# A change to a kernel

A Trainium2 kernel in raw Bass. Each change is traced through the code before it is run; then its result is given, and at the end why.

## The inputs

From the reference program:

~~~python
kernel_name = 'mk_vit_tower_d1_tok_img768_r4_075182'
~~~

The reference program's inputs, by name, type and shape:

~~~text
x: float32 [16, 3, 112, 112]
L0_tok_W_lin: float32 [192, 768]
L0_tok_b_lin: float32 [192]
L0_attn_Wqkv: float32 [576, 192]
L0_attn_Wp: float32 [192, 192]
L0_attn_bp: float32 [192]
L0_attn_w_q: float32 [12, 16]
L0_attn_w_k: float32 [12, 16]
L0_ffn_w_router: float32 [192, 8]
L0_ffn_wi: float32 [8, 192, 768]
L0_ffn_wo: float32 [8, 768, 192]
~~~

## The kernel

This version passes the check below. Parts that the changes do not touch are left out, as marked.

~~~python
from contextlib import ExitStack
import numpy as np
import concourse.bass as bass
from concourse import mybir
F32 = mybir.dt.float32
F32R = mybir.dt.float32r
BF16 = mybir.dt.bfloat16
ALU = mybir.AluOpType
ACT = mybir.ActivationFunctionType
AX = mybir.AxisListType
IMAGES, N_TOK, D = 16, 49, 192
PATCH = 768
KT = PATCH // 128
HEADS, HD = 12, 16
SCALE = float(HD) ** -0.5
EPS = 1e-5
E, F, CAP = 8, 768, 30
G, S = 8, 98
GH = G // 2
TH = GH * S
DA, DB = 128, 64
FT = F // 128
HS = GH * CAP
SLOTS = G * CAP
EC = E * CAP
NB = 12
B_COLS = 4 * N_TOK
A_COLS = 2 * B_COLS
QKV_J = DA + DB + DB + DB
QKV_W = 3 * QKV_J
SMALL = {}
def _place(name, width, at=[0]):
    SMALL[name] = (at[0], width)
    at[0] += width
# ... lines 35 to 41 left out
SMALL_FIRST = SMALL["wqk"][0] + SMALL["wqk"][1]
# ... lines 43 to 46 left out
_place("router_b", E)
_place("tri", S)
_place("ones", S)
_place("rank", GH * E)
_place("iota", CAP)
SMALL_W = sum(w for _, w in SMALL.values())
WO = F
WEXP = WO + FT * D
def build(nc, x_in, wtok_in, wqkv_in, small_in, wexp_in, wexp_b_in, out):
    ctx = ExitStack()
    with ctx:
        def sb(name, shape, dt=F32, scope=ctx):
            return scope.enter_context(nc.sbuf_tensor(name, shape, dt))
        def sem(name):
            return ctx.enter_context(nc.semaphore(name))
        ps = ctx.enter_context(nc.psum_tensor("ps", [128, 8, 512], F32))
        small = sb("small", [128, SMALL_W])
        def const(name, rows=128):
            at, w = SMALL[name]
            return small[0:rows, at:at + w]
        filler = sb("filler", [128, 512], BF16)
        tri = sb("tri", [S, S], BF16)
        ones = sb("ones", [S, S], BF16)
        blk = sb("blk", [128, 4, 128])
        h = sb("h", [S, G, D])
# ... lines 72 to 78 left out
        ACT_NORMS = (3, 4, 5)
# ... lines 80 to 110 left out
        def attention_tensors(half, names):
            return {n: sb(f"{n}{half}", [128, NB, N_TOK], F32, early) for n in names}
# ... lines 113 to 140 left out
        wqkv_loaded = sem("wqkv_loaded")
        tables_loaded = sem("tables_loaded")
        qkv_hi = sem("qkv_hi")
        qkv_lo = sem("qkv_lo")
        biased = sem("biased")
        cast_ready = sem("cast_ready")
        blk_ready = sem("blk_ready")
        tok_ready = sem("tok_ready")
# ... lines 149 to 160 left out
        proj_ready = {j: sem(f"{j}_ready") for j in "qkv"}
        proj_held = {j: sem(f"{j}_held") for j in "qkv"}
        att_logits = [sem(f"att_logits{a}") for a in (1, 2)]
        att_max = [sem(f"att_max{a}") for a in (1, 2)]
# ... lines 165 to 203 left out
        wo_loaded = [sem(f"wo_loaded{i}") for i in range(2)]
        wi_hi = sem("wi_hi")
        wi_lo = sem("wi_lo")
        wi_b_lo = sem("wi_b_lo")
        wo_hi = sem("wo_hi")
        wo_lo = sem("wo_lo")
        hid_psum = sem("hid_psum")
        hid_hi = sem("hid_hi")
# ... lines 212 to 218 left out
        block = ctx.enter_context(nc.Block())
        def blocks(bank):
            quads = ps[:, bank:bank + 2, :].rearrange("p b (h c) -> p (b h) c", h=2)[:, 0:NB // 4, 0:B_COLS]
            return quads.rearrange("p b (s n) -> p b s n", n=N_TOK)
        def a_blocks(bank):
            return ps[:, bank, :].rearrange("p (h c) -> p h c", h=2)[:, :, 0:B_COLS]
        def quads(t):
            return t.rearrange("p (b s) n -> p b s n", b=NB // 4)
        def spread(col):
            return col.rearrange("p (b s) -> p b s", b=NB // 4).unsqueeze(3).broadcast_to([128, NB // 4, 4, N_TOK])
        def normed(g, norm):
            p = norm * GH + g // 2
            by_act = [n in ACT_NORMS for n in range(p + 1)]
            return (xn_by_act, xn_by_dve)[not by_act[p]], 2 * (by_act.count(by_act[p]) - 1) + g % 2 + 1
        EMBED_BANK = 0
        TURN_BANK = 2
        PROJ_BANK = {"q": (4, 0), "k": (6, 6), "v": (4, 0)}
        LOGIT_BANK = ((2, 2), (6, 6))
        OUT_BANK = (4, 0)
        DISP_BANK = (4, 6, 2)
        Y_BANK = (6, 0)
        MIX_BANK = 2
        COMBT_BANK = (2, 6)
        COMB7T_BANK = 4
        def y_banks(e):
            bank = Y_BANK[e == E - 1]
            return ps[0:HS, bank:bank + 2, :]
        def dispatched(g, part):
            return ps[:, DISP_BANK[g % 3] + part, 0:2 * EC].rearrange("p (k e c) -> p k e c", k=2, e=E)
        def slots_of(t, g):
            return t[:, :, :, g * CAP:g * CAP + CAP]
        @block.sync
        def _(sp):
            half_k = KT // 2
            wtok_v = wtok_in.rearrange("p (k d) -> p k d", k=KT)
            x_v = x_in.rearrange("c p (k t) -> c p k t", k=KT)
            for k in (0, half_k):
                sp.dma_start(wtok[:, k:k + half_k, :], wtok_v[:, k:k + half_k, :]).then_inc(wtok_loaded[k // half_k], 16)
                sp.dma_start(x[:, 0, k:k + half_k], x_v[0, :, k:k + half_k]).then_inc(x_loaded[k // half_k], 16)
            sp.dma_start(small[:, 0:SMALL_FIRST], small_in[:, 0:SMALL_FIRST]).then_inc(small_loaded, 16)
            sp.dma_start(x[:, 1], x_v[1]).then_inc(x_loaded[2], 16)
            sp.dma_start(x[:, 2], x_v[2]).then_inc(x_loaded[3], 16)
            sp.dma_start(wqkv[:].rearrange("p k d -> p (k d)"), wqkv_in).then_inc(wqkv_loaded, 16)
            sp.dma_start(x[:, 3], x_v[3]).then_inc(x_loaded[4], 16)
            sp.dma_start(small[:, SMALL_FIRST:], small_in[:, SMALL_FIRST:]).then_inc(tables_loaded, 16)
            def load_in(e):
                sp.dma_start(raw[:, e % 2, 0:WO], wexp_in[e, :, 0:WO]).then_inc(wi_loaded[e % 2], 16)
                sp.dma_start(raw_b[:, e % 2, :], wexp_b_in[e]).then_inc(wi_loaded[e % 2], 16)
            def load_out(e):
                sp.dma_start(raw[:, e % 2, WO:WEXP], wexp_in[e, :, WO:WEXP]).then_inc(wo_loaded[e % 2], 16)
            def move_y(e):
                sp.wait_ge(y_held, e + 1)
                dst = y_all[CAP * (e % 4):CAP * (e % 4) + CAP, e // 4].rearrange("c (h g) d -> c h g d", h=2)
                for g in range(GH):
                    sp.dma_start(dst[:, :, g, :], y[g * CAP:g * CAP + CAP, e % 2]).then_inc(y_moved[e % 2], 16)
            for e in range(2):
                load_in(e)
                load_out(e)
            for e in range(2, E):
                sp.wait_ge(wi_hi, e - 1)
                sp.wait_ge(wi_lo, e - 1)
                sp.wait_ge(wi_b_lo, e - 1)
                load_in(e)
                sp.wait_ge(wo_hi, e - 1)
                sp.wait_ge(wo_lo, e - 1)
                load_out(e)
                if e >= 3:
                    move_y(e - 3)
            for e in range(E - 3, E - 1):
                move_y(e)
            for p in range(G // 2):
                sp.wait_ge(res_ready, p + 1)
                rows = out[2 * p * S:2 * (p + 1) * S, :].rearrange("(g s) d -> s g d", g=2)
                sp.dma_start(rows, res[:, 2 * p:2 * p + 2, :]).then_inc(stored, 16)
            sp.wait_ge(stored, 16 * (G // 2))
        @block.tensor
        def _(pe):
            def mm(o, a, b, first, last):
                return nc.tensor.matmul(o, a, b, start=first, stop=last)
            def mm3(o, a, b, first, last):
                mm(o, a[0], b[0], first, False)
                mm(o, a[0], b[1], False, False)
                return mm(o, a[1], b[0], False, last)
            def embed(g):
                if g > 0 and g % 2 == 0:
                    pe.wait_ge(x_loaded[g // 2 + 1], 16)
                if g >= 2:
                    pe.wait_ge(added, g - 1)
                for k in range(KT):
                    if g == 0 and k % (KT // 2) == 0:
                        pe.wait_ge(wtok_loaded[k // (KT // 2)], 16)
                        pe.wait_ge(x_loaded[k // (KT // 2)], 16)
                    last = mm(ps[0:S, EMBED_BANK + g % 2, 0:D], x[:, g // 2, k, (g % 2) * S:(g % 2) * S + S],
                              wtok[:, k, :], k == 0, k == KT - 1)
                last.then_inc(tok_ready, 1)
            def embed_parts(g):
                pe.wait_ge(x_part_lo, g // 2 - 1)
                pe.wait_ge(wtok_lo, 1)
                pe.wait_ge(added, g - 1)
                for k in range(KT):
                    last = mm3(ps[0:S, EMBED_BANK + g % 2, 0:D],
                               [p[:, g // 2 - 2, k, (g % 2) * S:(g % 2) * S + S] for p in x_part],
                               [p[:, k, :] for p in wtok_part], k == 0, k == KT - 1)
                last.then_inc(tok_ready, 1)
            def transposed(g, done):
                b = TURN_BANK + g % 2
                nc.tensor.transpose(ps[0:DA, b, 0:S], xn[:, g, 0:DA], const("ident", S)[:, 0:S])
                nc.tensor.transpose(ps[0:DB, b, 128:128 + S], xn[:, g, DA:D], const("ident", S)[:, 0:S]).then_inc(done, 1)
            def turn(g):
                pe.wait_ge(*normed(g, 0))
                if g in (4, 5):
                    pe.wait_ge(att_shift[0], 1)
                elif g >= 2:
                    pe.wait_ge(xnt_lo_ready, g - 1)
                transposed(g, tr_ready)
            def project(j, half):
                bank = PROJ_BANK[j][half]
                pe.wait_ge(xnt_lo_ready, GH * (half + 1))
                if (j, half) == ("q", 1):
                    pe.wait_ge(added, G)
                elif (j, half) == ("k", 1):
                    pe.wait_ge(att_shift[1], 1)
                elif j == "v":
                    pe.wait_ge(proj_held["q"], half + 1)
                n = "qkv".index(j)
                if half == 0:
                    pe.wait_ge(qkv_lo, 1 if j == "q" else 3)
                w0 = QKV_J * n
                t0 = TH * half
                def product(o, at, tokens, first, last):
                    hi, lo = (t[:, :, w0 + at:w0 + at + 128] for t in (wqkv_hi, wqkv_lo))
                    x_a, x_b = [t[:, tokens] for t in xnt_a], xnt_b[:, tokens]
                    mm3(o, (hi[:, 0, :], lo[:, 0, :]), x_a, first, False)
                    mm(o, hi[:, 1, :], x_b, False, False)
                    return mm(o, lo[:, 1, :], x_b, False, last)
                product(a_blocks(bank), 0, slice(t0, t0 + A_COLS), True, True)
                o = ps[:, bank + 1, 0:B_COLS]
                product(o, DA + DB, slice(t0, t0 + B_COLS), True, False)
                product(o, DA, slice(t0 + B_COLS, t0 + A_COLS), False, True).then_inc(proj_ready[j], 1)
            def logits(stage, half):
                bank = LOGIT_BANK[stage][half]
                if stage == 0:
                    pe.wait_ge(blk_ready, 4)
                    pe.wait_ge(xnt_lo_ready, GH * (half + 1))
                    pe.wait_ge(proj_held["q"], half + 1)
                    src = att[half]["q"]
                else:
                    pe.wait_ge(proj_held["k"], half + 1)
                    pe.wait_ge(kq_ready, half + 1)
                    src = att[half]["w"]
                src = src[:].rearrange("p s n -> p (s n)")
                mm(a_blocks(bank), blk[:, 2 * stage, :], src[:, 0:A_COLS], True, True)
                mm(ps[:, bank + 1, 0:B_COLS], blk[:, 2 * stage + 1, :], src[:, A_COLS:], True,
                   True).then_inc(att_logits[stage], 1)
            def fill(n, bank=7):
                for _ in range(n):
                    mm(ps[:, bank, :], filler[:, 0:128], filler[:], True, True)
            def acc(o, a, b, first, last):
                return nc.tensor.matmul(o, a, b, start=first, stop=last, skip_group_check=True)
            def out_operands(t, g):
                t = t[:].rearrange("p s n -> p (s n)")
                r, c = DB * (g // 2), A_COLS + g % 2 * S
                return t[:, g * S:g * S + S], t[r:r + DB, c:c + S], r
            def residual_q(half):
                bank = OUT_BANK[half]
                pe.wait_ge(proj_held["v"], half + 1)
                for g in range(GH):
                    q_a, q_b, r = out_operands(att[half]["q"], g)
                    o = ps[0:S, bank + g // 2, g % 2 * D:g % 2 * D + D]
                    acc(o[:, 0:DA], q_a, const("ident"), g % 2 == 0, False)
                    acc(o[:, DA:D], q_b, const("ident")[r:r + DB, r:r + DB], False, False)
            def attention_out(half):
                bank = OUT_BANK[half]
                pe.wait_ge(u_ready, half + 1)
                for g in range(GH):
                    o = ps[0:S, bank + g // 2, g % 2 * D:g % 2 * D + D]
                    u_a, u_b, r = out_operands(att[half]["w"], g)
                    acc(o, u_a, const("wp_a"), False, False)
                    last = acc(o, u_b, const("wp_b")[r:r + DB, :], False, g % 2 == 1)
                    if g % 2 == 1:
                        last.then_inc(attn_out, 1)
            def turn2(g):
                pe.wait_ge(*normed(g, 1))
                if g < 2:
                    pe.wait_ge(att_shift[0], 2)
                else:
                    pe.wait_ge(xn2t_ready, g - 1)
                transposed(g, tr2_ready)
            def router(p):
                for gg in (2 * p, 2 * p + 1):
                    pe.wait_ge(xn2t_ready, gg + 1)
                    at = gg % GH * E
                    o = ps[0:S, OUT_BANK[p // 2], at:at + E]
                    mm(o, xn2t_a[:, gg, :], const("router_a"), True, False)
                    last = mm(o, xn2t_b[:, gg, :], const("router_b", DB), False, True)
                last.then_inc(router_ready, 1)
            def cumulate(half):
                bank = OUT_BANK[half] + 1
                pe.wait_ge(first_ready, half + 1)
                mm(ps[0:S, bank, 0:GH * E], tri[:], chosen[:, half, 0, :], True, True)
                mm(ps[0:S, bank, GH * E:2 * GH * E], ones[:], chosen[:, half, 0, :], True, False)
                pe.wait_ge(choice_ready, half + 1)
                mm(ps[0:S, bank, GH * E:2 * GH * E], tri[:], chosen[:, half, 1, :], False, True).then_inc(cum_ready, 1)
            def dispatch(g):
                pe.wait_ge(x_lo_ready, g // 2 + 1)
# ... lines 424 to 436 left out
            def turn_comb(half):
# ... lines 438 to 441 left out
                for q in range(4):
                    g = GH * half + q
                    b = COMBT_BANK[half] + q // 2
                    for s in range(2):
                        c = (q % 2 * 2 + s) * 128
                        rows = (HS, HS - CAP)[s]
                        last = nc.tensor.transpose(ps[0:rows, b, c:c + S], comb[:, g, s * HS:s * HS + rows],
                                                   const("ident", S)[:, 0:S])
                last.then_inc(combT_psum, 1)
            def turn_comb7():
                pe.wait_ge(comb7_ready, 2)
                for g in range(G):
                    last = nc.tensor.transpose(ps[0:HS, COMB7T_BANK + g // GH, g % GH * 128:g % GH * 128 + S],
                                               comb7[:, g // GH, g % GH * HS:g % GH * HS + HS], const("ident", S)[:, 0:S])
                last.then_inc(comb7T_psum, 1)
            def expert_in(e, pairs=range(FT // 2)):
                pe.wait_ge(wi_hi, e + 1)
                pe.wait_ge(wi_lo, e + 1)
                pe.wait_ge(wi_b_lo, e + 1)
                buf = e % 2
                for pair in pairs:
                    for t in range(2):
                        f = 2 * pair + t
                        o = ps[:, 3 * buf + pair, t * SLOTS:t * SLOTS + SLOTS]
                        mm3(o, [w[buf][:, p, f * 128:f * 128 + 128] for p in range(2)], [p[:, 0, e, :] for p in ei], True, False)
                        mm(o, w_b[buf][:, f * 128:f * 128 + 128], ei[0][:, 1, e, :], False, False)
                        last = mm(o, w_b[buf][:, f * 128:f * 128 + 128], ei[1][:, 1, e, :], False, True)
                    last.then_inc(hid_psum, 1)
            def expert_out(e, buf):
                pe.wait_ge(wo_hi, e + 1)
                pe.wait_ge(wo_lo, e + 1)
                pe.wait_ge(hid_hi, 3 * (e + 1))
                pe.wait_ge(hid_lo, 3 * (e + 1))
                for half in range(2):
                    bank = ps[0:HS, Y_BANK[e == E - 1] + half, 0:2 * D]
                    for f in range(FT):
                        cols = slice(half * HS, half * HS + HS)
                        wo = w[buf][:, :, WO + f * D:WO + f * D + D]
                        acc(bank.rearrange("p (h d) -> p h d", h=2), h_hi[buf][:, f, cols], wo, f == 0, False)
                        last = acc(bank[:, 0:D], h_lo[buf][:, f, cols], wo[:, 0, :], False, f == FT - 1)
                last.then_inc(y_psum, 1)
            def mixed(g):
                return ps[0:S, MIX_BANK + g // 2, g % 2 * 256:g % 2 * 256 + D]
            pe.wait_ge(filler_ready, 1)
            fill(8)
            embed(0)
            embed(1)
            embed(2)
            embed(3)
            pe.wait_ge(small_loaded, 16)
            turn(0)
            turn(1)
            embed_parts(4)
            turn(2)
            turn(3)
            embed_parts(5)
            project("q", 0)
            project("k", 0)
            logits(0, 0)
            embed_parts(6)
            embed_parts(7)
            turn(4)
            turn(5)
            project("v", 0)
            turn(6)
            turn(7)
            logits(1, 0)
            residual_q(0)
            project("q", 1)
            project("k", 1)
            logits(0, 1)
            project("v", 1)
            pe.wait_ge(tables_loaded, 16)
            attention_out(0)
            residual_q(1)
            logits(1, 1)
            pe.wait_ge(att_shift[1], 2)
            fill(3)
            pe.wait_ge(att_exp[1], 2)
            fill(5)
            turn2(0)
            turn2(1)
            fill(2)
            attention_out(1)
            turn2(2)
            turn2(3)
            router(0)
            router(1)
            fill(4)
            turn2(4)
            turn2(5)
            turn2(6)
            turn2(7)
            router(2)
            router(3)
            fill(3)
            pe.wait_ge(cast_ready, 2)
            cumulate(0)
            fill(6, 7)
            dispatch(0)
            pe.wait_ge(route_shift, 2)
            fill(1, 0)
            dispatch(1)
            fill(3, 0)
            cumulate(1)
            fill(2, 0)
            dispatch(2)
            fill(1, 0)
            dispatch(3)
            dispatch(4)
            dispatch(5)
            dispatch(6)
            dispatch(7)
            turn_comb(0)
            pe.wait_ge(ei_hi_ready, G)
            pe.wait_ge(ei_lo_ready[0], GH)
            pe.wait_ge(ei_lo_ready[1], GH)
            expert_in(0, (0,))
            turn_comb7()
            expert_in(0, (1,))
            turn_comb(1)
            pe.wait_ge(combT_ready, 1)
# ... lines 564 to 592 left out
        def _(act):
            def copy_turned(g, ready, to_a, to_b, bank, done, count):
                act.wait_ge(ready, count)
                nc.scalar.activation(to_a, ps[0:DA, bank, 0:S], ACT.Copy)
                nc.scalar.activation(to_b, ps[0:DB, bank, 128:128 + S], ACT.Copy).then_inc(done, 1)
            def hold(j, half):
                bank = PROJ_BANK[j][half]
                act.wait_ge(proj_ready[j], half + 1)
                nc.scalar.activation(quads(att[half][j][:]), blocks(bank), ACT.Copy).then_inc(proj_held[j], 1)
            def att_exps(stage, half):
                act.wait_ge(att_shift[stage], half + 1)
                e = att[half]["e"]
                nc.scalar.activation(e[:], e[:], ACT.Exp).then_inc(att_exp[stage], 1)
            def turned1(g):
                bank, cols = TURN_BANK + g % 2, slice(g * S, g * S + S)
                act.wait_ge(tr_ready, g + 1)
                nc.scalar.activation(xnt_a[0][:, cols], ps[0:DA, bank, 0:S], ACT.Copy)
                nc.scalar.activation(xnt_b[0:DB, cols], ps[0:DB, bank, 128:128 + S], ACT.Copy).then_inc(xnt_hi_ready, 1)
            def split_wtok():
                for half_k in range(2):
                    act.wait_ge(wtok_loaded[half_k], 16)
                nc.scalar.activation(wtok_part[0][:], wtok[:], ACT.Copy).then_inc(wtok_hi, 1)
            def split_patches(c):
                act.wait_ge(x_loaded[c + 1], 16)
                nc.scalar.activation(x_part[0][:, c - 2], x[:, c], ACT.Copy).then_inc(x_part_hi, 1)
            def split_qkv(j):
                cols = slice(QKV_J * j, QKV_J * j + QKV_J)
                nc.scalar.activation(wqkv_hi[:, :, cols], wqkv[:, :, cols], ACT.Copy).then_inc(qkv_hi, 1)
            def turned2(g):
                copy_turned(g, tr2_ready, xn2t_a[:, g, :], xn2t_b[:, g, :], TURN_BANK + g % 2, xn2t_ready, g + 1)
            def norm_apply(p):
                act.wait_ge(ln_bias_ready, p - ACT_NORMS[0] + 1)
                for i in range(2):
                    g = 2 * (p % GH) + i
                    nc.scalar.activation(xn[:, g, :], h[:, g, :], ACT.Identity, bias=ln_bias[:, g:g + 1],
                                         scale=rstd[:, g:g + 1]).then_inc(xn_by_act, 1)
            def split_x(p):
                act.wait_ge(*normed(2 * p + 1, 1))
                gs = slice(2 * p, 2 * p + 2)
                nc.scalar.activation(x_hi[:, gs, 0:D], xn[:, gs, :], ACT.Copy)
                nc.scalar.activation(x_hi[:, gs, D:], xn[:, gs, DA:], ACT.Copy).then_inc(x_hi_ready, 1)
            def route_exps(half):
                act.wait_ge(route_shift, half + 1)
                gs = slice(GH * half, GH * half + GH)
                nc.scalar.activation(ex[:, gs, :], shifted[:, gs, :], ACT.Exp).then_inc(route_exp, 1)
            def slots_hi(g):
                act.wait_ge(ei_hi_psum, g + 1)
                nc.scalar.activation(slots_of(ei[0], g), dispatched(g, 0), ACT.Copy).then_inc(ei_hi_ready, 1)
            def slots_lo(g):
                act.wait_ge(ei_lo_psum, g + 1)
                nc.scalar.activation(slots_of(ei[1], g), dispatched(g, 1), ACT.Copy).then_inc(ei_lo_ready[0], 1)
            def split_in(e):
                act.wait_ge(wi_loaded[e % 2], 2 * 16 * (e // 2 + 1))
                if e >= 2:
                    act.wait_ge(hid_psum, 3 * (e - 1))
                nc.scalar.activation(w_b[e % 2][0:DB, :], raw_b[:, e % 2, :], ACT.Copy)
                nc.scalar.activation(w[e % 2][:, 0, 0:WO], raw[:, e % 2, 0:WO], ACT.Copy).then_inc(wi_hi, 1)
            def split_out(e):
                act.wait_ge(wo_loaded[e % 2], 16 * (e // 2 + 1))
                if e >= 2:
                    act.wait_ge(y_psum, e - 1)
                nc.scalar.activation(w[e % 2][:, 0, WO:WEXP], raw[:, e % 2, WO:WEXP], ACT.Copy).then_inc(wo_hi, 1)
            def hidden_hi(e, pairs=range(FT // 2)):
                for pair in pairs:
                    act.wait_ge(hid_psum, 3 * e + pair + 1)
                    if e >= 2 and pair == 0:
                        act.wait_ge(y_psum, e - 1)
                    nc.scalar.activation(h_hi[e % 2][:, 2 * pair:2 * pair + 2, :],
                                         ps[:, 3 * (e % 2) + pair, 0:2 * SLOTS].rearrange("p (t s) -> p t s", t=2),
                                         ACT.Relu).then_inc(hid_hi, 1)
            def turned_comb(half):
                act.wait_ge(combT_psum, half + 1)
                for s in range(2):
                    rows = (HS, HS - CAP)[s]
                    src = ps[0:rows, COMBT_BANK[half]:COMBT_BANK[half] + 2, :]
                    src = src.rearrange("p b (g e s) -> p b g e s", g=2, e=2)[:, :, :, s, 0:S]
                    dst = combT[0:rows, GH * half:GH * half + GH, s, :].rearrange("p (b g) s -> p b g s", b=2)
                    last = nc.scalar.activation(dst, src, ACT.Copy)
                last.then_inc(combT_ready, 1)
            def turned_comb7():
                act.wait_ge(comb7T_psum, 1)
                src = ps[0:HS, COMB7T_BANK:COMB7T_BANK + 2, :].rearrange("p b (g s) -> p b g s", g=GH)[:, :, :, 0:S]
                nc.scalar.activation(comb7T[:].rearrange("p (b g) s -> p b g s", b=2), src, ACT.Copy)\
                    .then_inc(comb7T_ready, 1)
            def low_y(e):
                act.wait_ge(y_psum, e + 1)
                if e >= 1:
                    act.wait_ge(y_held, e)
                nc.scalar.activation(y_low[:], y_banks(e)[:, :, D:2 * D], ACT.Copy).then_inc(y_low_held, 1)
            split_wtok()
            split_patches(2)
            act.wait_ge(wqkv_loaded, 16)
            for j in range(3):
                split_qkv(j)
            turned1(0)
            turned1(1)
            split_patches(3)
            turned1(2)
            turned1(3)
            hold("q", 0)
            hold("k", 0)
            att_exps(0, 0)
            turned1(4)
            turned1(5)
            norm_apply(3)
            hold("v", 0)
            turned1(6)
            turned1(7)
            split_in(0)
            att_exps(1, 0)
            split_out(0)
            hold("q", 1)
            hold("k", 1)
            att_exps(0, 1)
            hold("v", 1)
            split_in(1)
            att_exps(1, 1)
            norm_apply(4)
            turned2(0)
            turned2(1)
            split_x(0)
            norm_apply(5)
            split_x(1)
            turned2(2)
            turned2(3)
            turned2(4)
            turned2(5)
            route_exps(0)
            turned2(6)
            turned2(7)
            split_x(2)
            split_x(3)
            route_exps(1)
            for g in range(4):
                slots_hi(g)
                slots_lo(g)
            for g in range(4, 8):
                slots_hi(g)
            turned_comb(0)
            hidden_hi(0, (0,))
            turned_comb7()
            hidden_hi(0, (1,))
            turned_comb(1)
            hidden_hi(0, (2,))
            for e in range(E - 1):
                if e + 2 < E:
                    split_in(e + 2)
                hidden_hi(e + 1)
                split_out(e + 1)
                low_y(e)
            low_y(E - 1)
        @block.vector
        def _(dve):
            def norm_stats(p):
                g0 = 2 * (p % GH)
                for i in range(2):
                    (embedded, attended)[p // GH](g0 + i)
                for i in range(2):
                    dve.wait_ge(added, 2 * p + i + 1)
                    nc.vector.bn_stats(stats[:, g0 + i, :], h[:, g0 + i, :]).then_inc(ln_stats, 1)
                for i in range(2):
                    dve.wait_ge(ln_stats, 2 * p + i + 1)
                    nc.vector.bn_aggr(moments[:, g0 + i, :], stats[:, g0 + i, :]).then_inc(ln_moments, 1)
            def norm_apply(p):
                dve.wait_ge(ln_rstd, p + 1)
                for i in range(2):
                    g = 2 * (p % GH) + i
                    nc.vector.tensor_scalar(xn[:, g, :], h[:, g, :], moments[:, g, 0:1], rstd[:, g:g + 1],
                                            ALU.subtract, ALU.mult).then_inc(xn_by_dve, 1)
            def turned1(g):
                bank, cols = TURN_BANK + g % 2, slice(g * S, g * S + S)
                dve.wait_ge(xnt_hi_ready, g + 1)
                nc.vector.tensor_tensor(xnt_a[1][:, cols], ps[0:DA, bank, 0:S], xnt_a[0][:, cols].bitcast(F32), ALU.subtract)
                nc.vector.tensor_tensor(xnt_b[DB:128, cols], ps[0:DB, bank, 128:128 + S], xnt_b[0:DB, cols].bitcast(F32),
                                        ALU.subtract).then_inc(xnt_lo_ready, 1)
            def embedded(g):
                dve.wait_ge(tok_ready, g + 1)
                nc.vector.tensor_tensor(h[:, g, :], ps[0:S, EMBED_BANK + g % 2, 0:D], const("bias", S), ALU.add).then_inc(added, 1)
            def attended(g):
                dve.wait_ge(attn_out, g // 2 + 1)
                dve.wait_ge(biased, g // 2 + 1)
                bank = OUT_BANK[g // GH] + g % GH // 2
                nc.vector.tensor_tensor(h[:, g, :], ps[0:S, bank, g % 2 * D:g % 2 * D + D], h[:, g, :],
                                        ALU.add).then_inc(added, 1)
            def col(half, stage, n):
                return acol[:, half, stage, n, :]
            def softmax_shift(stage, half):
                lg, e = blocks(LOGIT_BANK[stage][half]), att[half]["e"]
                dve.wait_ge(att_logits[stage], half + 1)
                nc.vector.tensor_reduce(col(half, stage, 0).rearrange("p (b s) -> p b s", b=NB // 4), lg, AX.X,
                                        ALU.max).then_inc(att_max[stage], 1)
                dve.wait_ge(att_max[stage], half + 1)
                if stage == 1:
                    dve.wait_ge(att_weighted[0], half + 1)
                nc.vector.tensor_tensor(quads(e[:]), lg, spread(col(half, stage, 0)), ALU.subtract)\
                    .then_inc(att_shift[stage], 1)
            def softmax_sum(stage, half):
                dve.wait_ge(att_exp[stage], half + 1)
                nc.vector.tensor_reduce(col(half, stage, 1), att[half]["e"][:], AX.X, ALU.add).then_inc(att_sum[stage], 1)
                dve.wait_ge(att_sum[stage], half + 1)
                nc.vector.reciprocal(col(half, stage, 3), col(half, stage, 1)).then_inc(att_rsum[stage], 1)
            def softmax_mean(stage, half):
                dve.wait_ge(att_weighted[stage], half + 1)
                nc.vector.tensor_reduce(col(half, stage, 2), att[half]["w"][:], AX.X, ALU.add).then_inc(att_wsum[stage], 1)
                dve.wait_ge(att_wsum[stage], half + 1)
                dve.wait_ge(att_rsum[stage], half + 1)
                nc.vector.tensor_tensor(col(half, stage, 4), col(half, stage, 2), col(half, stage, 3), ALU.mult)\
                    .then_inc(att_glob[stage], 1)
                dve.wait_ge(att_glob[stage], half + 1)
                src, done = (("k", kq_ready), ("v", u_ready))[stage]
                dve.wait_ge(proj_held[src], half + 1)
                nc.vector.tensor_tensor(quads(att[half]["w"][:]), quads(att[half][src][:]),
                                        spread(col(half, stage, 4)), ALU.mult).then_inc(done, 1)
            steps = [0]
            def step(ins):
                steps[0] += 1
                ins.then_inc(route_step, 1)
                dve.wait_ge(route_step, steps[0])
            def per_group(c):
                return c.unsqueeze(2).broadcast_to([S, GH, E])
            def route_shifts(half):
                gs = slice(GH * half, GH * half + GH)
                lg = ps[0:S, OUT_BANK[half], 0:GH * E].rearrange("p (g e) -> p g e", g=GH)
                dve.wait_ge(router_ready, 2 * (half + 1))
                step(nc.vector.tensor_reduce(cols[:, half, 0, :], lg, AX.X, ALU.max))
                nc.vector.tensor_tensor(shifted[:, gs, :], lg, per_group(cols[:, half, 0, :]), ALU.subtract)\
                    .then_inc(route_shift, 1)
            def flat(t):
                return t.rearrange("p g e -> p (g e)")
            def route_first(half):
                gs = slice(GH * half, GH * half + GH)
                rank = const("rank", S)
                rank3 = rank.rearrange("p (g e) -> p g e", g=GH)
                first = chosen[:, half, 0, :].rearrange("p (g e) -> p g e", g=GH)
                dve.wait_ge(route_exp, half + 1)
                step(nc.vector.scalar_tensor_tensor(flat(ranked[:, gs, :]), flat(ex[:, gs, :]), 1.0, rank, ALU.is_ge, ALU.mult))
                step(nc.vector.tensor_reduce(cols[:, half, 3, :], ranked[:, gs, :], AX.X, ALU.max))
                nc.vector.tensor_tensor(first, rank3, per_group(cols[:, half, 3, :]), ALU.is_equal).then_inc(first_ready, 1)
                nc.vector.tensor_reduce(cols[:, half, 1, :], ex[:, gs, :], AX.X, ALU.add)
            def route_second(half):
                gs = slice(GH * half, GH * half + GH)
                rank3 = const("rank", S).rearrange("p (g e) -> p g e", g=GH)
                second = chosen[:, half, 1, :].rearrange("p (g e) -> p g e", g=GH)
                dve.wait_ge(first_ready, half + 1)
# ... lines 837 to 844 left out
            def route_slots(half):
                dve.wait_ge(choice_ready, half + 1)
                dve.wait_ge(cum_ready, half + 1)
                cum = ps[0:S, OUT_BANK[half] + 1, 0:2 * GH * E]
                nc.vector.tensor_tensor(slot2[:, half].rearrange("p c n -> p (c n)"), chosen[:, half].rearrange("p c n -> p (c n)"),
                                        cum, ALU.mult).then_inc(cum_used, 1)
                dve.wait_ge(cum_used, half + 1)
                nc.vector.tensor_tensor(slot[:, half, :], slot2[:, half, 0, :], slot2[:, half, 1, :], ALU.add).then_inc(slot_ready, 1)
            def one_hot(p):
                half, n = p // 2, 2 * E
                if p % 2 == 0:
                    dve.wait_ge(slot_ready, half + 1)
                at = p % 2 * n
                nc.vector.tensor_tensor(
                    disp[:, 2 * p:2 * p + 2, :].rearrange("p g (e c) -> p (g e) c", e=E),
                    slot[:, half, at:at + n].unsqueeze(2).broadcast_to([S, n, CAP]),
                    const("iota", S).unsqueeze(1).broadcast_to([S, n, CAP]), ALU.is_equal).then_inc(disp_ready, 1)
            def slots_lo(g):
                dve.wait_ge(ei_lo_psum, g + 1)
                nc.vector.tensor_copy(slots_of(ei[1], g), dispatched(g, 1)).then_inc(ei_lo_ready[1], 1)
            def hidden_lo(e):
                for pair in range(FT // 2):
                    dve.wait_ge(hid_hi, 3 * e + pair + 1)
                    if e >= 2 and pair == 0:
                        dve.wait_ge(y_psum, e - 1)
                    nc.vector.scalar_tensor_tensor(
                        h_lo[e % 2][:, 2 * pair:2 * pair + 2, :].rearrange("p t s -> p (t s)"),
                        ps[:, 3 * (e % 2) + pair, 0:2 * SLOTS], 0.0,
                        h_hi[e % 2][:, 2 * pair:2 * pair + 2, :].rearrange("p t s -> p (t s)").bitcast(F32),
                        ALU.max, ALU.subtract).then_inc(hid_lo, 1)
            def split_patches(c):
                dve.wait_ge(x_part_hi, c - 1)
                nc.vector.tensor_tensor(x_part[1][:, c - 2], x[:, c], x_part[0][:, c - 2].bitcast(F32),
                                        ALU.subtract).then_inc(x_part_lo, 1)
            def split_in_b(e):
                dve.wait_ge(wi_hi, e + 1)
                nc.vector.tensor_tensor(w_b[e % 2][DB:128, :], raw_b[:, e % 2, :], w_b[e % 2][0:DB, :].bitcast(F32),
                                        ALU.subtract).then_inc(wi_b_lo, 1)
            def hold_y(e):
                dve.wait_ge(y_low_held, e + 1)
                if e >= 2:
                    dve.wait_ge(y_moved[e % 2], 16 * GH * (e // 2))
                nc.vector.tensor_tensor(y[:, e % 2], y_banks(e)[:, :, 0:D], y_low[:], ALU.add).then_inc(y_held, 1)
            nc.vector.memset(filler[:], 1.0).then_inc(filler_ready, 1)
            dve.wait_ge(small_loaded, 16)
            at = SMALL["wqk"][0]
            for j in range(4):
                nc.vector.tensor_scalar(blk[:, j, :], const("mask"), small[:, at + j:at + j + 1], SCALE, ALU.mult,
                                        ALU.mult).then_inc(blk_ready, 1)
            norm_stats(0)
            split_patches(2)
            norm_apply(0)
            norm_stats(1)
            turned1(0)
            turned1(1)
            norm_apply(1)
            turned1(2)
            turned1(3)
            norm_stats(2)
            split_patches(3)
            norm_apply(2)
            softmax_shift(0, 0)
            softmax_sum(0, 0)
            norm_stats(3)
            turned1(4)
            turned1(5)
            softmax_mean(0, 0)
            turned1(6)
            turned1(7)
            softmax_shift(1, 0)
            split_in_b(0)
            softmax_sum(1, 0)
            softmax_mean(1, 0)
            softmax_shift(0, 1)
            softmax_sum(0, 1)
            softmax_mean(0, 1)
            norm_stats(4)
            softmax_shift(1, 1)
            norm_stats(5)
            softmax_sum(1, 1)
            softmax_mean(1, 1)
            dve.wait_ge(tables_loaded, 16)
            nc.vector.tensor_copy(tri[:], const("tri", S)).then_inc(cast_ready, 1)
            nc.vector.tensor_copy(ones[:], const("ones", S)).then_inc(cast_ready, 1)
            norm_stats(6)
            norm_stats(7)
            norm_apply(6)
            route_shifts(0)
            norm_apply(7)
            route_first(0)
            route_second(0)
            route_shifts(1)
            route_slots(0)
            one_hot(0)
            route_first(1)
            route_second(1)
            one_hot(1)
            route_slots(1)
            one_hot(2)
            one_hot(3)
            for g in range(4, 8):
                slots_lo(g)
            split_in_b(1)
            hidden_lo(0)
            for e in range(E):
                if e + 2 < E:
                    split_in_b(e + 2)
                if e + 1 < E:
                    hidden_lo(e + 1)
                hold_y(e)
            for p in range(4):
                dve.wait_ge(mix_psum, p + 1)
                nc.vector.tensor_tensor(res[:, 2 * p:2 * p + 2, :],
                                        ps[0:S, MIX_BANK + p, :].rearrange("p (g d) -> p g d", g=2)[:, :, 0:D],
                                        h[:, 2 * p:2 * p + 2, :], ALU.add).then_inc(res_ready, 1)
        @block.gpsimd
        def _(pool):
            def inverse_std(p):
                gs = slice(2 * (p % GH), 2 * (p % GH) + 2)
                pool.wait_ge(ln_moments, 2 * p + 2)
                nc.gpsimd.tensor_tensor(var[:, gs], moments[:, gs, 1], const("eps", S), ALU.add).then_inc(ln_var, 1)
                if p in ACT_NORMS:
                    nc.gpsimd.tensor_tensor(minus_mean[:, gs], moments[:, gs, 0], const("minus", S), ALU.mult).then_inc(ln_minus, 1)
                pool.wait_ge(ln_var, p + 1)
                nc.gpsimd.tensor_tensor(rstd[:, gs], var[:, gs], const("power", S), ALU.pow).then_inc(ln_rstd, 1)
                if p in ACT_NORMS:
                    pool.wait_ge(ln_minus, p - ACT_NORMS[0] + 1)
                    pool.wait_ge(ln_rstd, p + 1)
                    nc.gpsimd.tensor_tensor(ln_bias[:, gs], minus_mean[:, gs], rstd[:, gs], ALU.mult).then_inc(ln_bias_ready, 1)
            def weigh(stage, half):
                pool.wait_ge(att_exp[stage], half + 1)
                src = "qk"[stage]
                pool.wait_ge(proj_held[src], half + 1)
                if stage == 1:
                    pool.wait_ge(att_logits[1], half + 1)
                nc.gpsimd.tensor_tensor(att[half]["w"][:], att[half]["e"][:], att[half][src][:], ALU.mult)\
                    .then_inc(att_weighted[stage], 1)
            def split_qkv(j):
                cols = slice(QKV_J * j, QKV_J * j + QKV_J)
                pool.wait_ge(qkv_hi, j + 1)
                nc.gpsimd.tensor_tensor(wqkv_lo[:, :, cols], wqkv[:, :, cols], wqkv_hi[:, :, cols].bitcast(F32),
                                        ALU.subtract).then_inc(qkv_lo, 1)
            def bias(p):
                pool.wait_ge(*normed(2 * p + 1, 0))
                gs = slice(2 * p, 2 * p + 2)
                nc.gpsimd.tensor_tensor(h[:, gs, :], h[:, gs, :], const("bp", S).unsqueeze(1).broadcast_to([S, 2, D]),
                                        ALU.add).then_inc(biased, 1)
            def split(e, hi, done, a, b):
                pool.wait_ge(hi, e + 1)
                nc.gpsimd.tensor_tensor(w[e % 2][:, 1, a:b], raw[:, e % 2, a:b], w[e % 2][:, 0, a:b].bitcast(F32),
                                        ALU.subtract).then_inc(done, 1)
            def split_in(e):
                split(e, wi_hi, wi_lo, 0, WO)
            def split_out(e):
                split(e, wo_hi, wo_lo, WO, WEXP)
            def split_x(p):
                pool.wait_ge(x_hi_ready, p + 1)
                gs = slice(2 * p, 2 * p + 2)
                nc.gpsimd.tensor_tensor(x_lo[:, gs, 0:D], xn[:, gs, :], x_hi[:, gs, 0:D].bitcast(F32), ALU.subtract)
                nc.gpsimd.tensor_tensor(x_lo[:, gs, D:], xn[:, gs, DA:], x_hi[:, gs, D:].bitcast(F32), ALU.subtract)\
                    .then_inc(x_lo_ready, 1)
            def gates(half):
                gs = slice(GH * half, GH * half + GH)
                n = GH * E
                pool.wait_ge(rsum_ready, half + 1)
                pool.wait_ge(choice_ready, half + 1)
                nc.gpsimd.tensor_tensor(gate[:, half, 0, :], chosen[:, half, 0, :], chosen[:, half, 1, :], ALU.add)\
                    .then_inc(gate_step, 1)
                nc.gpsimd.tensor_tensor(gate[:, half, 1, :].rearrange("p (g e) -> p g e", g=GH), ex[:, gs, :],
                                        cols[:, half, 2, :].unsqueeze(2).broadcast_to([S, GH, E]), ALU.mult)\
                    .then_inc(gate_step, 1)
                pool.wait_ge(gate_step, 3 * half + 2)
                nc.gpsimd.tensor_tensor(gate[:, half, 2, :], gate[:, half, 0, :], gate[:, half, 1, :], ALU.mult)\
                    .then_inc(gate_step, 1)
                pool.wait_ge(gate_step, 3 * half + 3)
                pool.wait_ge(disp_ready, 2 * half + 2)
                nc.gpsimd.tensor_tensor(comb[:, gs, :].rearrange("p g (e c) -> p (g e) c", e=E),
                                        disp[:, gs, :].rearrange("p g (e c) -> p (g e) c", e=E).bitcast(F32),
                                        gate[:, half, 2, :].unsqueeze(2).broadcast_to([S, n, CAP]), ALU.mult)\
                    .then_inc(comb_ready, 1)
                own = comb7[:, half, :].rearrange("p (g n) -> p g n", g=GH)[:, :, 0:CAP]
                last_gate = gate[:, half, 2, :].rearrange("p (g e) -> p g e", g=GH)[:, :, E - 1:E]
                nc.gpsimd.tensor_tensor(own, disp[:, gs, EC - CAP:EC].bitcast(F32), last_gate.broadcast_to([S, GH, CAP]),
                                        ALU.mult).then_inc(comb7_ready, 1)
            nc.gpsimd.memset(comb7[:], 0.0).then_inc(comb7_zero, 1)
            pool.wait_ge(comb7_zero, 1)
            pool.wait_ge(small_loaded, 16)
            pool.wait_ge(wtok_hi, 1)
            nc.gpsimd.tensor_tensor(wtok_part[1][:], wtok[:], wtok_part[0][:].bitcast(F32), ALU.subtract).then_inc(wtok_lo, 1)
            inverse_std(0)
            split_qkv(0)
            inverse_std(1)
            split_qkv(1)
            split_qkv(2)
            inverse_std(2)
            pool.wait_ge(tables_loaded, 16)
            bias(0)
            bias(1)
            weigh(0, 0)
            inverse_std(3)
            bias(2)
            weigh(1, 0)
            bias(3)
            split_in(0)
            weigh(0, 1)
            split_out(0)
            inverse_std(4)
            weigh(1, 1)
            inverse_std(5)
            split_x(0)
            inverse_std(6)
            inverse_std(7)
            split_x(1)
            split_in(1)
            split_x(2)
            split_x(3)
            gates(0)
            gates(1)
            for e in range(E - 1):
                if e + 2 < E:
                    split_in(e + 2)
                split_out(e + 1)
def kernel(**inputs):
    import concourse.bacc as _bacc
    from concourse.bass_utils import run_bass_kernel_spmd as _run
    a = {k: np.asarray(v) for k, v in inputs.items()}
    f32 = np.float32
    xi = a["x"].reshape(IMAGES, 3, 7, 16, 7, 16).transpose(3, 5, 1, 0, 2, 4).reshape(KT, 128, 4, 2 * S)
    xi = np.ascontiguousarray(xi.transpose(2, 1, 0, 3)).reshape(4, 128, KT * 2 * S)
    wt = np.ascontiguousarray(a["L0_tok_W_lin"].T.reshape(KT, 128, D).transpose(1, 0, 2)).reshape(128, KT * D)
    wq = a["L0_attn_Wqkv"].T
    wqkv = np.zeros((128, 2, QKV_W), f32)
    for k, rows in enumerate((slice(0, DA), slice(DA, D))):
        n = rows.stop - rows.start
        for j in range(3):
            at = QKV_J * j
            wqkv[:n, k, at:at + DA] = wq[rows, D * j:D * j + DA]
            wqkv[:n, k, at + DA + DB:at + DA + 2 * DB] = wq[rows, D * j + DA:D * j + D]
    wqkv[DB:, 1] = wqkv[:DB, 1]
    small = np.zeros((128, SMALL_W), f32)
    def put(name, value):
        at, w = SMALL[name]
        value = np.asarray(value)
        small[:value.shape[0], at:at + w] = value
    put("bias", np.broadcast_to(a["L0_tok_b_lin"], (128, D)))
    head = np.arange(128) // HD
    put("bp", np.broadcast_to(a["L0_attn_bp"], (128, D)))
    put("mask", (head[:, None] == head[None, :]).astype(f32))
    wqv, wkv = a["L0_attn_w_q"].reshape(D), a["L0_attn_w_k"].reshape(D)
    put("wqk", np.stack([wqv[:DA], np.tile(wqv[DA:], 2), wkv[:DA], np.tile(wkv[DA:], 2)], axis=1))
    put("ident", np.eye(128, dtype=f32))
# ... lines 1096 to 1099 left out
    put("router_b", a["L0_ffn_w_router"][DA:])
    put("tri", np.triu(np.ones((S, S), f32)))
    put("ones", np.ones((S, S), f32))
    put("rank", np.broadcast_to(np.tile(E - np.arange(E, dtype=f32), GH), (S, GH * E)))
    put("iota", np.broadcast_to(np.arange(1, CAP + 1, dtype=f32), (S, CAP)))
# ... lines 1105 to 1115 left out
    args = [nc.dram_tensor(k, v.shape, F32, kind="ExternalInput").ap() for k, v in arrays.items()]
    out = nc.dram_tensor("out_0_dram", (IMAGES * N_TOK, D), F32, kind="ExternalOutput").ap()
# ... lines 1118 to 1121 left out
~~~

## The check

Each version is built for the chip and then run in the instruction-level simulator with its race detector on. The run must end, and the outputs must be finite and agree with the reference within bounds. A version can fail by a data race, a semaphore race, a deadlock, NaN or inf, wrong values, a read of memory that it has not written, or a refusal by the build. The simulator fills memory that was never written with NaN and refuses most reads of bytes that still belong to an earlier tile. The race detector takes semaphore waits and drains, with what follows from them, as order. Queue order serves between TensorE's matmuls and transposes, except in the row-tile case below; on another engine it does not order a compute instruction's write after an earlier compute instruction's read, whatever the distance. It also counts as data races, when nothing orders them, two engines on one PSUM bank and 32-partition quadrant, reads included; two matmuls from different row tiles of one tiling mode into one bank and quadrant; and two Pool instructions in which different Q7 cores both read or both write the same 16 partitions, the cores being counted from each operand's start partition. A wait on an engine's compute instruction covers its earlier compute instructions. Most reads of SBUF or PSUM bytes last written under another tensor's name are refused, padding included.

## Change 1, to the kernel above

~~~diff
--- before.py
+++ after.py
@@ -503,18 +503,21 @@
             turn(4)
             turn(5)
             project("v", 0)
+            pe.wait_ge(proj_held["k"], 1)
+            fill(5)
             turn(6)
             turn(7)
+            residual_q(0)
             logits(1, 0)
-            residual_q(0)
             project("q", 1)
+            fill(4)
+            logits(0, 1)
             project("k", 1)
-            logits(0, 1)
             project("v", 1)
             pe.wait_ge(tables_loaded, 16)
             attention_out(0)
+            logits(1, 1)
             residual_q(1)
-            logits(1, 1)
             pe.wait_ge(att_shift[1], 2)
             fill(3)
             pe.wait_ge(att_exp[1], 2)
@@ -689,6 +692,7 @@
             split_patches(3)
             turned1(2)
             turned1(3)
+            split_in(0)
             hold("q", 0)
             hold("k", 0)
             att_exps(0, 0)
@@ -698,12 +702,14 @@
             hold("v", 0)
             turned1(6)
             turned1(7)
-            split_in(0)
             att_exps(1, 0)
+            hold("q", 1)
             split_out(0)
-            hold("q", 1)
+            act.wait_ge(tables_loaded, 16)
+            nc.scalar.activation(tri[:], const("tri", S), ACT.Copy).then_inc(cast_ready, 1)
+            nc.scalar.activation(ones[:], const("ones", S), ACT.Copy).then_inc(cast_ready, 1)
+            att_exps(0, 1)
             hold("k", 1)
-            att_exps(0, 1)
             hold("v", 1)
             split_in(1)
             att_exps(1, 1)
@@ -900,22 +906,22 @@
             norm_apply(1)
             turned1(2)
             turned1(3)
+            split_patches(3)
             norm_stats(2)
-            split_patches(3)
             norm_apply(2)
+            split_in_b(0)
             softmax_shift(0, 0)
+            norm_stats(3)
             softmax_sum(0, 0)
-            norm_stats(3)
             turned1(4)
             turned1(5)
             softmax_mean(0, 0)
             turned1(6)
             turned1(7)
             softmax_shift(1, 0)
-            split_in_b(0)
             softmax_sum(1, 0)
+            softmax_shift(0, 1)
             softmax_mean(1, 0)
-            softmax_shift(0, 1)
             softmax_sum(0, 1)
             softmax_mean(0, 1)
             norm_stats(4)
@@ -924,8 +930,6 @@
             softmax_sum(1, 1)
             softmax_mean(1, 1)
             dve.wait_ge(tables_loaded, 16)
-            nc.vector.tensor_copy(tri[:], const("tri", S)).then_inc(cast_ready, 1)
-            nc.vector.tensor_copy(ones[:], const("ones", S)).then_inc(cast_ready, 1)
             norm_stats(6)
             norm_stats(7)
             norm_apply(6)
@@ -1045,8 +1049,8 @@
             bias(2)
             weigh(1, 0)
             bias(3)
+            weigh(0, 1)
             split_in(0)
-            weigh(0, 1)
             split_out(0)
             inverse_std(4)
             weigh(1, 1)
~~~

### Trace

1. The diff in order.
   - PE: adds `pe.wait_ge(proj_held["k"], 1)` and `fill(5)` (bank 7) after `project("v", 0)`.
   - PE: `residual_q(0)` (banks 4, 5) goes before `logits(1, 0)` (banks 6, 7). `fill(4)` (bank 7) follows `project("q", 1)` (banks 0, 1). `logits(0, 1)` (banks 2, 3) precedes `project("k", 1)` (banks 6, 7). `logits(1, 1)` precedes `residual_q(1)`.
   - ACT: `split_in(0)` goes before `hold("q", 0)`; `hold("q", 1)` before `split_out(0)`; the tri/ones casts arrive; `att_exps(0, 1)` goes before `hold("k", 1)`.
   - DVE: `split_patches(3)`, `split_in_b(0)`, `norm_stats(3)` and `softmax_shift(0, 1)` move earlier; the casts leave.
   - Pool: `weigh(0, 1)` goes before `split_in(0)`.

2. Does `fill(5)` hit a live bank 7? Its last data there is k of half 0, written by `project("k", 0)` and read by `hold("k", 0)`. The new wait `proj_held["k"] >= 1` orders that read before the fill. The later `logits(1, 0)` write is a TensorE instruction. This place closes.

3. `residual_q(0)` waits `proj_held["v"] >= 1`, so banks 4 and 5 have been drained by `hold("v", 0)`, and ACT held q earlier, so that wait covers q. It starts its groups with `g % 2 == 0` per bank, and nothing else writes banks 4 and 5 before `attention_out(0)`. Closed.

4. `fill(4)` defaults to `bank=7` and writes `ps[:, 7, :]`, all 512 columns on 128 partitions. What is live there? `logits(1, 0)` uses `LOGIT_BANK[1][0]` = 6 and writes `ps[:, bank + 1, 0:B_COLS]` = bank 7, columns 0 to 195, then increments `att_logits[1]` to 1. On DVE, `softmax_shift(1, 0)` reads `blocks(6)`, banks 6 and 7, twice: once in `tensor_reduce` and once in the subtract that increments `att_shift[1]`.

5. Which waits stand between those logits and `fill(4)`? Only those of `project("q", 1)`.
   - `xnt_lo_ready >= 8` is met by DVE `turned1(7)`, which precedes `softmax_shift(1, 0)`.
   - `added >= 8`: `norm_stats(p)` adds two each, so p = 3 brings it to 8, and that call is earlier still.
   - `n = 0` and half 1 give no `qkv_lo` wait.
   
   None of them covers the two DVE reads. `att_shift[1] >= 1` stands in `project("k", 1)`, after the fill. `logits(0, 1)` waits `proj_held["q"] >= 2`, which would imply the shift through ACT `att_exps(1, 0)`, but it too comes after the fill.

6. Could DVE reach its reads only after the fill by some order? Its wait is `att_logits[1] >= 1`, attached to the logits matmul; the fill increments nothing. The reads are therefore unordered with it both ways. The Trainium skill's PSUM page states that TensorE writing and VectorE reading one bank and quadrant at once is a collision. Fill data of 128 would also replace logits. This is a failure of ordering on bank 7, quadrants 0 to 3.

7. Does a deadlock stop the run first? DVE `split_in_b(0)` needs `wi_hi` 1; ACT `split_in(0)` needs only `wi_loaded[0]` 32, loaded without a condition, after `turned1(3)`. `norm_stats(3)` needs `tok_ready` 8, from `embed_parts(7)` on PE, which needs `x_part_lo` 2 and `added` 6, both earlier on DVE. `softmax_shift(0, 1)` needs `att_logits[0]` 2, which needs `hold("q", 1)`, which needs `project("q", 1)`. No cycle.

8. Pool `weigh(0, 1)` needs `att_exp[0]` 2, from ACT `att_exps(0, 1)`, which needs `att_shift[0]` 2 from step 7. `logits(0, 1)` writes banks 2 and 3 after `xnt_lo_ready` 8, which also covers the shift of half 0. `project("k", 1)` has its `att_shift[1]` wait. `logits(1, 1)` waits `proj_held["k"]` 2 and `kq_ready` 2, so banks 6 and 7 are free.

9. Casts: ACT waits `tables_loaded` 16 and writes tri and ones as bf16 in SBUF; `cumulate(0)` follows `cast_ready` 2, now incremented by ACT alone. DVE's moved calls write separate per-half `e` tensors. The placement of `w` and `w_b` is among omitted lines and is not guessed at.

10. Weighing: the order of calls is live, and the build sees nothing illegal in the printed lines. The first fault is step 4's `fill(4)` against `softmax_shift(1, 0)` on bank 7, unordered on every schedule. Wrong logits would be its consequence, behind the race. Forecast: a data race.

Verdict before the run: it fails with a data race (chance of passing: 3 in 100).

### Result

The version failed with a data race.

~~~text
PsumBankConflict: PSUM bank conflict (core 0): DVE READ(ps) and the earlier PE WRITE(ps) both use PSUM bank 7, partitions 0-31, and nothing orders them: the earlier instruction is PE instruction #201 and engine DVE is only synchronized with PE instructions through #182.
Prior Instruction I-413 :  PE Matmult out=[dt.float32@ps_set+3584:[[4096, 128], [1, 512]]] in=[dt.bfloat16@filler_set:[[512, 128], [1, 512]], dt.bfloat16@filler_set:[[512, 128], [1, 128]]] start_tensor_calc=True stop_tensor_calc=True tile_size=(128, 128) tile_position=(0, 0) 
Current Instruction I-1598 : DVE TensorReduce wait:S[att_logits2]>=1 out=[dt.float32@acol_set+60:[[240, 128], [1, 12]]] in=[dt.float32@ps_set+3072:[[4096, 128], [256, 3], [49, 4], [1, 49]]] op=AluOpType.max axis=AxisListType.X  update:S[att_max2]++1
~~~

## Trying a fix

Step 4 and step 5 found it: PE #201 is a matmul of `fill(4)` on bank 7, and the DVE `TensorReduce` waiting `att_logits2` >= 1 is the maximum in `softmax_shift(1, 0)`. PE #182 is DVE's last ordering point. The fill needs a bank already drained there.

~~~diff
--- before.py
+++ after.py
@@ -511,5 +511,5 @@
             logits(1, 0)
             project("q", 1)
-            fill(4)
+            fill(4, 2)
             logits(0, 1)
             project("k", 1)
~~~

Bank 2 last held the turned groups 4 and 6. `project("q", 1)` has waited for `xnt_lo_ready` 8, which covers both the ACT and DVE reads, and `turn(4)` waited for `att_shift[0]`. `logits(0, 1)` then restarts the bank, so no filler value survives. No wait is added, hence no new cycle. The remaining risk is a second fault hidden by this one, likely only where the moved `split_in(0)` meets an omitted tensor placement. Chance of passing: 88 in 100.

The patched version passed the check.

The run confirms that `fill(4, 2)` clears the reported pair and that the check finds no second fault; the patched version was not run on a chip. It cures the fault, adds no wait and gives up no part of the change. Waiting for `att_shift[1] >= 1` before the fill would also order bank 7. The try's words "so no filler value survives" are too strong: in bank 2 `logits(0, 1)` writes only columns 0 to 195 and 256 to 451, so the fill's values stay after it in columns 196 to 255 and 452 to 511, which `blocks(2)` does not read. The forecast's remaining risk rested on omitted placements, and it did not appear.

## Why change 1 failed

The rule, from the check and the Trainium skill's PSUM page: two engines on one bank and quadrant need an order, even where both only read. That page gives `PSUM_COLLISION` and wrong read data when they overlap; by the code, a fill that lands before the reads replaces logits with 128. A chip is exposed.

Before the change no fill stood there, and the `att_shift[1] >= 1` wait in `project("k", 1)` guarded the next write of banks 6 and 7.

The trace in hindsight. The forecast was right, by the real cause, and step 5 decided it. One phrase of step 9 is false, without weight for the forecast: of the DVE calls moved earlier, only `softmax_shift(0, 1)` writes an `e` tensor, while `split_patches(3)` writes `x_part[1]`, `split_in_b(0)` writes `w_b`, and `norm_stats(3)` writes `h`, `stats` and `moments`. The failing run settles that `fill(5)` is not the reported write, since it precedes the logits matmul that the reduce waits for. The deadlock and buffer checks of steps 7 to 9 went untested past that report; the patched version, which keeps the moved calls, ran to the end and passed. Step 9 left the placement of `w` and `w_b` open because those lines are left out; the pass shows no fault from it in this order.

To carry over. When a filler matmul is added or moved, list who last wrote the bank that it writes and who still reads it, then find what orders those reads before the filler, or give it a bank whose reads are already ordered before it; a guard inside the next call comes too late.
